# A change to a kernel

A Trainium2 kernel in raw Bass. Each change is traced through the code before it is run; then its result is given, and at the end why.

## The inputs

From the reference program:

~~~python
kernel_name = 'mk_sandwich_d2_jaxref_r8_1ccd9b'
~~~

The reference program's inputs, by name, type and shape:

~~~text
L0_attn_x: float32 [1, 1024, 256]
L0_attn_Wq: float32 [256, 256]
L0_attn_bq: float32 [256]
L0_attn_Bq: float32 [16, 256]
L0_attn_Aq: float32 [256, 16]
L0_attn_Wk: float32 [256, 256]
L0_attn_bk: float32 [256]
L0_attn_Bk: float32 [16, 256]
L0_attn_Ak: float32 [256, 16]
L0_attn_Wv: float32 [256, 256]
L0_attn_bv: float32 [256]
L0_attn_Bv: float32 [16, 256]
L0_attn_Av: float32 [256, 16]
L0_attn_Wo: float32 [256, 256]
L0_attn_bo: float32 [256]
L0_attn_Bo: float32 [16, 256]
L0_attn_Ao: float32 [256, 16]
L0_ffn_Wg: float32 [2, 256, 8]
L0_ffn_bg: float32 [2, 8]
L0_ffn_Wup: float32 [6, 256, 128]
L0_ffn_bup: float32 [6, 128]
L0_ffn_Wsw: float32 [6, 128, 128]
L0_ffn_bsw: float32 [6, 128]
L0_ffn_Wdn: float32 [6, 128, 256]
L0_ffn_bdn: float32 [6, 256]
L0_ffn_Wsu: float32 [256, 256]
L0_ffn_bsu: float32 [256]
L0_ffn_Wsa: float32 [128, 128]
L0_ffn_bsa: float32 [128]
L0_ffn_Wsd: float32 [256, 256]
L0_ffn_bsd: float32 [256]
L1_attn_Wq: float32 [256, 256]
L1_attn_Wk: float32 [256, 64]
L1_attn_Wv: float32 [256, 64]
L1_attn_Wo: float32 [256, 256]
L1_ffn_router_w: float32 [8, 256]
L1_ffn_gate_w: float32 [8, 512, 256]
L1_ffn_up_w: float32 [8, 512, 256]
L1_ffn_down_w: float32 [8, 256, 512]
~~~

## The kernel

This version passes the check below. Parts that the changes do not touch are left out, as marked.

~~~python
from contextlib import ExitStack
import numpy as np
import concourse.bass as bass
from concourse import mybir
F32 = mybir.dt.float32
F32R = mybir.dt.float32r
BF16 = mybir.dt.bfloat16
ALU = mybir.AluOpType
ACT = mybir.ActivationFunctionType
AX = mybir.AxisListType
P = 128
T = 1024
NT = T // P
HALF = 512
D = 256
NC = D // P
HEADS, HD = 16, 16
GROUPS, GH = 4, 4
PARTS = 3
Q_SLOT = [0, 0, 0, 1, 1, 2]
K_SLOT = [0, 1, 2, 0, 1, 0]
SLOTS = len(Q_SLOT)
KS = SLOTS * HD
KM = KS + PARTS
VW = HD + 1
BIG = -3.0e38
EPS = 1e-5
N0 = 8
E0 = 6
ROUNDS = 2
E1 = 8
I1 = 512 // P
# ... lines 33 to 38 stand in the diff
    with ctx:
        ctx.enter_context(nc.sbuf_tensor("arena", [P, ARENA], mybir.dt.uint8))
        build(nc, a, out, ctx)
def build(nc, a, out, ctx):
    K = 1024
    base = nc.sbuf_base - ARENA
    def sb(name, shape, dt, at):
        size = int(np.prod(shape[1:])) * (2 if dt == BF16 else 4)
        assert at % 32 == 0 and at + size <= ARENA, (name, at, size)
        return nc.alloc_sbuf_tensor_at(name, shape, dt, offset=base + at)
    A_, C_, D_, E_, F_, G_, H_, I_, J_ = (0, 24 * K, 56 * K, 80 * K, 96 * K, 105 * K, 129 * K, 177 * K, 189 * K)
    x_res = sb("x_res", [P, NT, D], F32, A_)
    xhi = sb("xhi", [P, NC, T], F32R, A_ + 8 * K)
# ... lines 52 to 57 stand in the diff
    rot = sb("rot", [P, 2, 2, HALF], F32, E_ + 8 * K)
    o_t = sb("o_t", [P, 2, HALF], F32, E_)
    attn = sb("attn", [P, NT, D], F32, E_ + 4 * K)
    vaug = sb("vaug", [P, NT, 288], F32, F_)
    pt = sb("pt", [P, 6, 2, HALF], F32, G_)
    wqkv_hi = sb("wqkv_hi", [P, 3, NC, D], F32R, G_)
    wqkv_lo = sb("wqkv_lo", [P, 3, NC, D], F32R, G_ + 6 * K)
# ... lines 65 to 74 left out
    ident_b = small("ident_b", [P, P], BF16)
# ... lines 76 to 78 left out
    mask_b = small("mask_b", [P, 2, P], BF16)
# ... lines 80 to 89 left out
    mx = small("mx", [P, 2, 16, 2], F32)
# ... lines 91 to 94 left out
    rden = small("rden", [P, 2, 4, GH], F32)
# ... lines 96 to 103 left out
    w_up_hi, w_up_lo = (sb(f"w_up_{i}", [P, N0, NC, P], F32R, H_ + 20 * K * j) for j, i in enumerate(("hi", "lo")))
    w_sw_hi, w_sw_lo = (sb(f"w_sw_{i}", [P, N0, P], F32R, H_ + 8 * K + 20 * K * j) for j, i in enumerate(("hi", "lo")))
    w_dn_hi, w_dn_lo = (sb(f"w_dn_{i}", [P, N0, D], F32R, H_ + 12 * K + 20 * K * j) for j, i in enumerate(("hi", "lo")))
    wg_sb = small("wg_sb", [P, ROUNDS, NC, 8], F32)
    res_t = sb("res_t", [P, NC, T], F32, C_)
    xc_t = sb("xc_t", [P, NC, T], F32, C_ + 8 * K)
    wb0 = sb("wb0", [P, 2, E0, HALF], F32, C_ + 16 * K)
# ... lines 111 to 126 left out
    w1q_hi, w1q_lo = (sb(f"w1q_{i}", [P, 2, NC, D], F32R, G_ + 6784 * j) for j, i in enumerate(("hi", "lo")))
    w1k_hi, w1k_lo = (sb(f"w1k_{i}", [P, 2, NC, P], F32R, G_ + 4096 + 6784 * j) for j, i in enumerate(("hi", "lo")))
    w1v_hi, w1v_lo = (sb(f"w1v_{i}", [P, NC, 64], F32R, G_ + 6144 + 6784 * j) for j, i in enumerate(("hi", "lo")))
    rope = sb("rope", [P, 2, T], F32, G_ + 14 * K)
    w1 = [[sb(f"w1_{n}{b}", [P, 3, 1024], F32R, H_ + 24 * K * b + 12 * K * j) for j, n in enumerate(("hi", "lo"))]
          for b in range(2)]
    raw1 = [stage, sb("stage2", [P, 3072], F32, D_)]
    wb1 = sb("wb1", [P, E1, T], F32, C_)
# ... lines 135 to 150 left out
    PS = ctx.enter_context(nc.psum_tensor("PS", [P, 8, HALF], F32))
    sems = {}
    def sem(name):
        assert name not in sems, name
        sems[name] = ctx.enter_context(nc.semaphore(name))
        return sems[name]
    class Stage:
# ... lines 158 to 173 left out
    scr_q = nc.dram_tensor("scr_q", [2, PARTS, P, T], BF16).ap()
    scr_k = nc.dram_tensor("scr_k", [2, PARTS, P, T], BF16).ap()
# ... lines 176 to 183 left out
    class Start(Stage):
# ... lines 185 to 208 left out
            for m in range(4):
                for c in range(NC):
                    mm = pe.matmul(PS[:, 4 + m, D * c:D * c + D], lora[:, 1, m, P * c:P * c + P], lora[:, 0, m, :],
                                   start=True, stop=True)
                mm.then_inc(s_lora, 1)
        @staticmethod
        def gpsimd(pool):
# ... lines 216 to 221 stand in the diff
        y = sem("norm_done_by_act")
        y_dve = sem("norm_done_by_dve")
        norms = act_tiles = dve_tiles = 0
        def __init__(self, act_tiles):
            self.stat0, self.pool0, self.y0 = 2 * NT * Norm.norms, 2 * POWER_STEPS * Norm.norms, Norm.act_tiles
            self.y0_dve = Norm.dve_tiles
            Norm.norms += 1
            Norm.act_tiles += act_tiles
            Norm.dve_tiles += NT - act_tiles
# ... lines 231 to 252 left out
        def apply_dve(self, dve, hf, src, dst):
            dve.wait_ge(self.step, self.pool0 + POWER_STEPS * hf + 2)
            for t in range(4 * hf, 4 * hf + 4):
                dve.tensor_scalar(dst(t), src(t), mv[:, t, 0:1], rstd[:, t:t + 1], ALU.subtract, ALU.mult)\
                   .then_inc(self.y_dve, 1)
    def norms(tag, work, src=None, wait_src=None, wait_x=None, transposed=True, keep=None,
              split_later=False):
# ... lines 260 to 271 stand in the diff
                    for hf in range(2):
                        wait_src(dve, hf)
                        post.moments(dve, hf, src)
                for hf in range(2):
                    if src:
                        for t in range(4 * hf, 4 * hf + 4):
                            dve.wait_ge(post.y, post.y0 + t + 1)
                            dve.tensor_tensor(x_res[:, t, :], x_res[:, t, :], work[:, t, :], ALU.add).then_inc(s_new, 1)
                        dve.wait_ge(s_new, 4 * hf + 4)
# ... lines 281 to 283 left out
                        pre.moments(dve, hf, lambda t: x_res[:, t, :])
                if transposed:
                    pre.apply_dve(dve, 1, lambda t: x_res[:, t, :], lambda t: work[:, t, :])
                    if not split_later:
                        Norms.split(dve)
            @staticmethod
            def split(dve):
# ... lines 291 to 300 stand in the diff
                    if n:
                        for hf in range(2):
                            n.power(pool, hf)
            @staticmethod
            def tensor(pe):
                if transposed:
                    pe.wait_ge(s_id, 16)
                    for hf in range(2):
                        if hf == 0:
                            pe.wait_ge(pre.y, pre.y0 + 4)
                        else:
                            pe.wait_ge(pre.y_dve, pre.y0_dve + 4)
                        for c in range(NC):
# ... lines 314 to 320 stand in the diff
                    for hf in range(2):
                        post.apply(act, hf, src, lambda t: work[:, t, :])
                if transposed:
                    if wait_x:
                        wait_x(act, 0)
                    pre.apply(act, 0, lambda t: x_res[:, t, :], lambda t: work[:, t, :])
# ... lines 327 to 339 stand in the diff
    def bank_tile(t):
        return PS[:, 4 + t // 2, D * (t % 2):D * (t % 2) + D]
    xn = sb("xn", [P, NT, D], F32, G_ + 12 * K)
    pre0 = norms("pre0", xn, wait_x=lambda eng, hf: eng.wait_ge(s_x[hf], 16), split_later=True)
    s_weff = sem("w_eff")
    s_whi = sem("w_eff_hi")
    s_wlo = sem("w_eff_lo")
    def w0(m, lo):
        if m == 3:
            return wo_lo if lo else wo_hi
        return (wqkv_lo if lo else wqkv_hi)[:, m, :, :]
    class Weights0(Stage):
        @staticmethod
        def vector(dve):
# ... lines 354 to 358 left out
            pre0.split(dve)
            for m in range(4):
                dve.wait_ge(s_whi, m + 1)
                dve.tensor_tensor(w0(m, 1)[:], weff[:, m, :, :], w0(m, 0)[:].bitcast(F32), ALU.subtract)\
                   .then_inc(s_wlo, 1)
        @staticmethod
        def scalar(act):
            for m in range(4):
                act.wait_ge(s_weff, m + 1)
                act.activation(w0(m, 0)[:], weff[:, m, :, :], ACT.Copy).then_inc(s_whi, 1)
    class Constants(Stage):
        @staticmethod
        def gpsimd(pool):
# ... lines 372 to 375 left out
            pool.memset(ka[0][96:99, :, :], 1.0).then_inc(s_cst_b, 1)
            pool.wait_ge(s_cst_b, 3)
            pool.memset(ka[1][96:99, :, :], 1.0).then_inc(s_cst_b, 1)
# ... lines 379 to 381 left out
            pool.tensor_copy(ident_b[:], ident[:]).then_inc(s_cst_b, 1)
            pool.wait_ge(s_cst_b, 5)
            pool.tensor_copy(mask_b[:], mask_raw[:]).then_inc(s_cst_b, 1)
# ... lines 385 to 389 left out
            pool.tensor_tensor(bo_st[32:64, :], bo_b[32:64, :], bo_st[32:64, :].bitcast(F32), ALU.subtract)\
                .then_inc(s_cst_b, 1)
    stages.append(pre0)
# ... lines 393 to 402 left out
    def split_parts(tag, units):
        s_f = sem(tag + "_f32")
        s_p1, s_d, s_p2, s_p3 = (sem(tag + x) for x in ("_part1", "_rest", "_part2", "_part3"))
        class Split:
            f, p1, d, p2, p3 = s_f, s_p1, s_d, s_p2, s_p3
            @staticmethod
            def free(eng, n):
                if n >= 2:
                    eng.wait_ge(s_p1, n - 1)
                    eng.wait_ge(s_d, n - 1)
            @staticmethod
            def act_first(act, n):
                dst, hf = units[n]
                act.wait_ge(s_f, n + 1)
                act.activation(dst[:, 0, HALF * hf:HALF * hf + HALF], qf[:, n % 2, :], ACT.Copy).then_inc(s_p1, 1)
            @staticmethod
            def act_second(act, n):
                dst, hf = units[n]
                act.wait_ge(s_d, n + 1)
                act.activation(dst[:, 1, HALF * hf:HALF * hf + HALF], qd[:, n % 2, :], ACT.Copy).then_inc(s_p2, 1)
# ... lines 423 to 429 left out
            def dve_first(dve, n):
                dst, hf = units[n]
                Split.dve_free(dve, n)
                dve.tensor_tensor(qd[:, n % 2, :], qf[:, n % 2, :], dst[:, 0, HALF * hf:HALF * hf + HALF],
                                  ALU.subtract).then_inc(s_d, 1)
            @staticmethod
            def dve_second(dve, n):
                dst, hf = units[n]
                dve.wait_ge(s_p2, n + 1)
                dve.wait_ge(s_d, n + 1)
                dve.tensor_tensor(dst[:, 2, HALF * hf:HALF * hf + HALF], qd[:, n % 2, :],
                                  dst[:, 1, HALF * hf:HALF * hf + HALF], ALU.subtract).then_inc(s_p3, 1)
# ... lines 442 to 445 left out
    s_v0 = sem("v0_product")
    s_vaug0 = sem("v0_ready")
    s_scr0 = [sem(f"qk0_in_scratch{m}") for m in range(2)]
    def store_parts0(sp, m):
        for op, scr in enumerate((scr_q, scr_k)):
            sp.wait_ge(split0.p3, 4 * m + 2 * op + 2)
            sp.dma_start(scr[m].rearrange("s p t -> p s t"), parts[2 * m + op][:]).then_inc(s_scr0[m], 16)
    class Project0(Stage):
        @staticmethod
# ... lines 455 to 461 stand in the diff
                product(pe, PS[:, 4 + n % 2, :],
                        lambda c: wqkv_hi[:, op, c, P * m:P * m + P], lambda c: wqkv_lo[:, op, c, P * m:P * m + P],
                        lambda c: xhi[:, c, h], lambda c: xlo[:, c, h], NC).then_inc(s_qk0, 1)
            for n in range(NT):
                t = slice(P * n, P * n + P)
                if n >= 4:
                    pe.wait_ge(s_vaug0, n - 3)
                product(pe, PS[:, (6, 7, 2, 3)[n % 4], 0:D], lambda c: xhi[:, c, t], lambda c: xlo[:, c, t],
# ... lines 470 to 481 left out
        def vector(dve):
            for n, (op, m, hf) in enumerate(units0):
                split0.dve_free(dve, n)
                dve.scalar_tensor_tensor(qd[:, n % 2, :], PS[:, 4 + n % 2, :], bqk[:, op, m:m + 1],
                                         parts[2 * m + op][:, 0, HALF * hf:HALF * hf + HALF], ALU.add, ALU.subtract)\
# ... lines 487 to 491 left out
            for n in range(NT):
                dve.wait_ge(s_v0, n + 1)
                dve.tensor_tensor(vaug[:, n, 0:HEADS * VW].rearrange("p (h w) -> p h w", w=VW)[:, :, 0:HD],
                                  PS[:, (6, 7, 2, 3)[n % 4], 0:D].rearrange("p (h w) -> p h w", w=HD),
                                  bv_b[:].rearrange("p (h w) -> p h w", w=HD), ALU.add).then_inc(s_vaug0, 1)
# ... lines 497 to 500 left out
    def attention(tag, causal, s_scr, scr_count, v_ready, kv_heads, store_rest, extra_pool=None):
        units = [(g, qh) for g in range(GROUPS) for qh in range(2)]
        steps, tstart = [], []
        for u, (g, qh) in enumerate(units):
            tstart.append(len(steps))
            for kt in range(4 * (qh + 1) if causal else NT):
                steps.append((u, kt, max(0, P * kt - HALF * qh) if causal else 0))
        tstart.append(len(steps))
        NS = len(steps)
        tiles, send = [], []
        for u, (g, qh) in enumerate(units):
            for hl in range(GH):
                for qt in range(4):
                    keys = P * (4 * qh + qt + 1) if causal else T
                    for kh in range(-(-keys // HALF)):
                        tiles.append((u, hl, qt, kh, min(HALF, keys - HALF * kh)))
            send.append(len(tiles))
        assert len(tiles) == 4 * NS
        n_kh = [1 if causal and qh == 0 else 2 for g, qh in units]
        s_s = sem(tag + "_scores")
        s_max = sem(tag + "_tile_max")
# ... lines 522 to 524 left out
        s_nmT = sem(tag + "_max_transposed")
        s_nmE = sem(tag + "_max_evacuated")
        s_nmR = [sem(f"{tag}_max_rows{i}") for i in range(2)]
        s_T = sem(tag + "_scoresT")
        s_e = sem(tag + "_exp")
        s_pv = sem(tag + "_pv")
        s_oE = sem(tag + "_out_evacuated")
# ... lines 532 to 559 stand in the diff
            attn_ready = s_at
            pv = s_pv
            n_steps = NS
            @staticmethod
            def sync(sp):
# ... lines 565 to 586 stand in the diff
                    if v >= 2:
                        pool.wait_ge(s_nmT, v - 1)
                    k = NM * v
                    pool.tensor_copy(nmp[:, b, 0, :], nmd[:, b, :]).then_inc(s_nm, 1)
                    pool.wait_ge(s_nm, k + 1)
                    pool.tensor_tensor(nmf[:, b, :], nmd[:, b, :], nmp[:, b, 0, :], ALU.subtract).then_inc(s_nm, 1)
                    pool.wait_ge(s_nm, k + 2)
                    pool.tensor_copy(nmp[:, b, 1, :], nmf[:, b, :]).then_inc(s_nm, 1)
                    pool.wait_ge(s_nm, k + 3)
                    pool.tensor_tensor(nmp[:, b, 2, :], nmf[:, b, :], nmp[:, b, 1, :], ALU.subtract).then_inc(s_nm, 1)
                    if extra_pool:
                        extra_pool(pool, v)
            @staticmethod
            def tensor(pe):
                misc = [None]
                def misc_free():
                    if misc[0]:
                        pe.wait_ge(*misc[0])
# ... lines 605 to 620 stand in the diff
                    pe.wait_ge(s_nm, NM * v + NM)
                    pe.transpose(PS[0:48, 7, 0:64].bitcast(BF16), nmp[:, v % 2, :, :].rearrange("p s r -> p (s r)"),
                                 ident_b[:]).then_inc(s_nmT, 1)
                    misc[0] = (s_nmE, v + 1)
                def out_tiles(v):
                    misc_free()
                    pe.wait_ge(s_oE, v + 1)
# ... lines 628 to 631 left out
                def pv(s):
                    u, kt, q0 = steps[s]
                    g, qh = units[u]
                    pe.wait_ge(s_e, 2 * s + 2)
                    if kt == 0 and u >= 1:
                        pe.wait_ge(s_oE, u)
                    last = s == tstart[u + 1] - 1
                    for hl in range(GH):
                        w = VW * (g if k_once else GH * g + hl)
                        m = pe.matmul(PS[32 * hl:32 * hl + 32, 6, q0:HALF], vaug[:, kt, w:w + 32],
                                      pt[:, (2 * s + hl // 2) % 6, hl % 2, q0:HALF], start=kt == 0, stop=last)
                    m.then_inc(s_pv, 1)
                pe.wait_ge(s_cst_b, CONSTS)
# ... lines 645 to 653 stand in the diff
                            while done < send[v]:
                                s_tile(done)
                                done += 1
                            max_rows(v)
                        if s == tstart[v + 1] + 2:
                            out_tiles(v)
                    if s < NS:
                        u, kt, q0 = steps[s]
                        g, qh = units[u]
                        if s == tstart[u]:
                            pe.wait_ge(s_nmR[u % 2], 48 * (u // 2 + 1))
                        for pr in range(2):
                            pair = 2 * s + pr
                            if pair >= 2:
                                pe.wait_ge(s_e, pair - 1)
                            for hl in (2 * pr, 2 * pr + 1):
# ... lines 670 to 676 stand in the diff
                            m.then_inc(s_T, 1)
                            for _ in range(1):
                                if done < tiles_before(s + 1):
                                    s_tile(done)
                                    done += 1
                    if 1 <= s <= NS:
                        pv(s - 1)
                    if s < NS:
                        while done < tiles_before(s + 1):
                            s_tile(done)
                            done += 1
                    assert s < NS or done == len(tiles)
            @staticmethod
            def scalar(act):
                def max_evac(v):
# ... lines 692 to 694 left out
                    act.activation(nmt[:, v % 2, :], PS[0:48, 7, 0:64].bitcast(BF16), ACT.Copy).then_inc(s_nmE, 1)
                max_evac(0)
                for s in range(NS + 1):
                    for v in range(1, len(units)):
                        if s == max(1, tstart[v] - 3):
                            max_evac(v)
                    if s < NS:
                        q0 = steps[s][2]
                        for pr in range(2):
# ... lines 704 to 707 left out
                            act.activation(pt[:, pair % 6, :, q0:HALF], PS[:, 2 + 2 * pr:4 + 2 * pr, q0:HALF],
                                           ACT.Exp, scale=0.25).then_inc(s_e, 1)
                    for v in range(len(units)):
                        if s == tstart[v + 1]:
# ... lines 712 to 714 left out
                            act.activation(o_t[:, v % 2, :], PS[:, 6, :], ACT.Copy).then_inc(s_oE, 1)
            @staticmethod
            def vector(dve):
                def normalise(v):
                    g, qh = units[v]
# ... lines 720 to 723 left out
                    dve.reciprocal(rden[:, v % 2, :, :], o[:, :, :, HD]).then_inc(s_rd, 1)
                    dve.wait_ge(s_rd, v + 1)
                    dve.tensor_tensor(attn[:, 4 * qh:4 * qh + 4, GH * HD * g:GH * HD * (g + 1)]
                                      .rearrange("p t (h w) -> p t h w", w=HD), o[:, :, :, 0:HD],
                                      rden[:, v % 2, :, :].unsqueeze(3).broadcast_to([P, 4, GH, HD]), ALU.mult).then_inc(s_at, 1)
                todo = list(range(len(units)))
                for i in range(len(tiles)):
                    u, hl, qt, kh, w = tiles[i]
                    while todo and i >= tiles_before(tstart[todo[0] + 1] + 3) and tiles_before(tstart[todo[0] + 1] + 3) < len(tiles):
                        normalise(todo.pop(0))
# ... lines 734 to 740 stand in the diff
                        if u >= 2:
                            dve.wait_ge(s_nm, NM * (u - 2) + 2)
                        dve.tensor_reduce(nmd[:, u % 2, :], mx[:, u % 2, :, 0:n_kh[u]], AX.X, ALU.max, negate=True)\
                           .then_inc(s_neg, 1)
                while todo:
# ... lines 746 to 754 stand in the diff
            @staticmethod
            def tensor(pe):
                for hf in range(2):
                    pe.wait_ge(att.attn_ready, 7 + hf)
                    for c in range(NC):
# ... lines 760 to 770 stand in the diff
                        m = pe.matmul(bank_tile(n), sel[:, 0, :], bias[:], start=False, stop=True)
                    m.then_inc(s_o, 1)
            @staticmethod
# ... lines 774 to 788 stand in the diff
    up_raw = stage[:, 0:2048]
    CH = 512
    def flat(t):
        v = t[:]
        while v.ndim > 2:
            v = v.rearrange("p a b -> p (a b)") if v.ndim == 3 else v.rearrange("p a b c -> p (a b c)")
        return v
# ... lines 796 to 805 left out
    def split_f0(pool, v):
# ... lines 807 to 809 left out
        for n in range(2 * (v - 1), min(2 * v, len(f0_chunks))):
            piece, raw, hi, lo = f0_chunks[n]
# ... lines 812 to 815 left out
            pool.tensor_copy(hi, raw).then_inc(s_wf, 1)
            pool.wait_ge(s_wf, 2 * n + 1)
            pool.tensor_tensor(lo, raw, hi.bitcast(F32), ALU.subtract).then_inc(s_wf, 1)
# ... lines 819 to 827 left out
    post0 = pre_f0 = norms("to_f0", work0, bank_tile, lambda dve, hf: dve.wait_ge(out0.ready, 4 * hf + 4), keep=res_t)
# ... lines 829 to 840 left out
    class Steps:
        def __init__(self, s, at=0):
            self.sem, self.at = s, at
        def wait(self, eng, k):
            self.at += k
            eng.wait_ge(self.sem, self.at)
    def stack_weights(dve, step, w, st):
        dve.tensor_copy(st[:, :, 0:8], w[:]).then_inc(step.sem, 1)
        step.wait(dve, 1)
        dve.tensor_tensor(st[:, :, 32:40], w[:], st[:, :, 0:8].bitcast(F32), ALU.subtract).then_inc(step.sem, 1)
# ... lines 851 to 892 left out
    class Ffn0(Stage):
# ... lines 894 to 897 left out
        def tensor(pe):
            def gate(q):
# ... lines 900 to 902 left out
                if q < 2:
                    pe.wait_ge(pre_f0.kept, 2 * q + 2)
# ... lines 905 to 920 left out
                pe.wait_ge(s_gE, q + 1)
                if e:
                    pe.wait_ge(s_wbe, n)
                pe.matmul(PS[:, 7, :], sel[:, e, :], wt0[:, q % 2, :], start=True, stop=True).then_inc(s_wbm, 1)
            def up(k):
                q, n = divmod(k, N0)
# ... lines 927 to 933 stand in the diff
                    pe.wait_ge(s_g, k - 3)
                else:
                    pe.wait_ge(pre_f0.kept, k + 1)
                h = slice(HALF * hf, HALF * hf + HALF)
                product(pe, PS[:, k % 4, :], lambda c: w_up_hi[:, n, c, :], lambda c: w_up_lo[:, n, c, :],
                        lambda c: xhi[:, c, h], lambda c: xlo[:, c, h], NC).then_inc(s_up, 1)
# ... lines 940 to 980 left out
        def scalar(act):
            def keep_spread(k, first):
                for q in range(NQ):
                    for e in range(first, E0, 2):
                        if k == spread_slot(q, e):
# ... lines 986 to 988 left out
                            act.activation(wb0[:, q % 2, e, :], PS[:, 7, :], ACT.Copy).then_inc(s_wbe, 1)
            for k in range(NK0 + ULAG):
                for q in range(NQ):
                    if k == rows_slot(q):
# ... lines 993 to 995 left out
                        act.activation(wt0[:, q % 2, :], PS[0:96, 7, :], ACT.Copy).then_inc(s_gE, 1)
# ... lines 997 to 1006 left out
                if FLAG <= k <= NK0 + FLAG - 1:
# ... lines 1008 to 1011 left out
                    act.activation(g_hi[:, j % 3, :], f_g[:, j % 2, :], ACT.Copy).then_inc(s_ghi, 1)
# ... lines 1013 to 1020 left out
                if q is not None and q < 2:
                    for c in range(NC):
                        act.wait_ge(s_acc, 2 * q + c + 1)
                        act.activation(xhi[:, c, HALF * (q % 2):HALF * (q % 2) + HALF],
                                       xc_t[:, c, HALF * (q % 2):HALF * (q % 2) + HALF], ACT.Copy).then_inc(s_xh, 1)
        @staticmethod
        def vector(dve):
# ... lines 1028 to 1030 left out
            dve.tensor_tensor(bst[64:96, :], bst_raw[64:96, :], bst[64:96, :].bitcast(F32), ALU.subtract)\
               .then_inc(s_f0c, 1)
            dve.wait_ge(s_f0c, 3)
            def gate(q, part):
# ... lines 1035 to 1038 left out
                if part == 0:
# ... lines 1040 to 1045 left out
                    dve.tensor_reduce(g_m[:], gl[:], AX.X, ALU.max).then_inc(s_gs, 1)
                    dve.wait_ge(s_gs, at + 2)
                    dve.tensor_tensor(g_w[:], gl[:], g_m[:].unsqueeze(2).broadcast_to([P, 4, 8]), ALU.subtract)\
# ... lines 1049 to 1051 left out
                elif part == 1:
# ... lines 1053 to 1058 left out
                    dve.tensor_reduce(g_rank[:], g_gt[:], AX.X, ALU.add).then_inc(s_gs, 1)
                elif part == 2:
# ... lines 1061 to 1064 left out
                    dve.tensor_reduce(g_m[:], g_w[:], AX.X, ALU.add).then_inc(s_gs, 1)
# ... lines 1066 to 1072 left out
                    dve.tensor_tensor(wst[:, :, 32:40], gl[:], wst[:, :, 0:8].bitcast(F32), ALU.subtract).then_inc(s_gs, 1)
                    dve.tensor_copy(wst[:, :, 64:72], wst[:, :, 0:8].bitcast(F32)).then_inc(s_gs, 1)
            for k in range(NK0 + ULAG + 1):
                q = sum_slot(k - 1)
                if q is not None:
                    hf = q % 2
                    dve.wait_ge(s_dn, N0 * (q + 1))
                    if q == 0:
                        dve.wait_ge(pre_f0.kept, 4)
# ... lines 1082 to 1085 left out
                if FLAG <= k <= NK0 + FLAG - 1:
# ... lines 1087 to 1102 left out
                    dve.tensor_tensor(g_lo[:, j % 3, :], f_g[:, j % 2, :], g_hi[:, j % 3, :].bitcast(F32), ALU.subtract)\
                       .then_inc(s_glo, 1)
                if k < NK0:
# ... lines 1106 to 1108 left out
                    dve.scalar_tensor_tensor(h_lo[:, k % 2, :], PS[:, k % 4, :], b_up[:, k % N0:k % N0 + 1],
                                             h_hi[:, k % 2, :].bitcast(F32), ALU.add, ALU.subtract).then_inc(s_hlo, 1)
                q = sum_slot(k - 1)
                if q is not None and q < 2:
                    hf = q % 2
                    for c in range(NC):
                        h = slice(HALF * hf, HALF * hf + HALF)
                        dve.wait_ge(s_xh, 2 * q + c + 1)
                        dve.tensor_tensor(xlo[:, c, h], xc_t[:, c, h], xhi[:, c, h].bitcast(F32), ALU.subtract)\
# ... lines 1118 to 1160 left out
    for hi, lo, n in A1:
        for c in range(0, n, 512):
            w = min(512, n - c)
            a1_chunks.append((at, w, hi[:, c:c + w], lo[:, c:c + w]))
# ... lines 1165 to 1173 left out
    def attn1_hi(dve, n):
        c, w, hi, lo = a1_chunks[n]
# ... lines 1176 to 1178 left out
        dve.tensor_copy(hi, stage[:, c:c + w]).then_inc(s_a1h, 1)
    def attn1_lo(pool, n):
        c, w, hi, lo = a1_chunks[n]
        pool.wait_ge(s_a1h, n + 1)
        pool.tensor_tensor(lo, stage[:, c:c + w], hi.bitcast(F32), ALU.subtract).then_inc(s_a1, 1)
    def tokens_again(tag, src_t, wait_src):
        s_t = sem(tag + "_back")
        class Back(Stage):
            ready = s_t
            @staticmethod
            def tensor(pe):
                for t in range(NT):
# ... lines 1191 to 1195 left out
                    m.then_inc(s_t, 1)
        return Back
    if UPTO >= 2:
# ... lines 1199 to 1202 left out
        post_f0 = pre1 = norms("to_attn1", work_f0, bank_tile, lambda dve, hf: dve.wait_ge(back0.ready, 4 * hf + 4))
# ... lines 1204 to 1213 left out
    s_a1c = sem("attn1_constants")
    def store_parts1(sp, m):
        for i, (scr, n) in enumerate(((scr_q, 2), (scr_k, 4)) if m == 0 else ((scr_q, 6),)):
            sp.wait_ge(split1.p3, n)
            sp.dma_start(scr[m].rearrange("s p t -> p s t"), parts[2 * m + i][:]).then_inc(s_scr1[m], 16)
    class Project1(Stage):
        @staticmethod
# ... lines 1221 to 1227 stand in the diff
                for r in range(2):
                    if op == "q":
                        hi, lo = (lambda c: w1q_hi[:, r, c, P * m:P * m + P]), (lambda c: w1q_lo[:, r, c, P * m:P * m + P])
                    else:
                        hi, lo = (lambda c: w1k_hi[:, r, c, :]), (lambda c: w1k_lo[:, r, c, :])
                    mm = product(pe, PS[:, 4 + 2 * (n % 2) + r, :], hi, lo, lambda c: xhi[:, c, h], lambda c: xlo[:, c, h], NC)
                mm.then_inc(s_qk1, 1)
            for n in range(NT):
                t = slice(P * n, P * n + P)
                mm = product(pe, PS[:, 2, 64 * n:64 * n + 64], lambda c: xhi[:, c, t], lambda c: xlo[:, c, t],
# ... lines 1238 to 1247 left out
        def gpsimd(pool):
# ... lines 1249 to 1251 left out
            pool.memset(ka[0][96:99, :, :], 1.0).then_inc(s_a1c, 1)
# ... lines 1253 to 1259 left out
        def vector(dve):
# ... lines 1261 to 1278 left out
            dve.tensor_copy(vaug[:, :, 0:GROUPS * VW].rearrange("p t (h w) -> p t h w", w=VW)[:, :, :, 0:HD],
                            PS[:, 2, :].rearrange("p (t h w) -> p t h w", t=NT, w=HD)).then_inc(s_vaug1, 1)
# ... lines 1281 to 1286 left out
    def load_expert(eng, e):
        if e >= 2:
            eng.wait_ge(s_w1l, 3 * (e - 1))
        eng.dma_start(raw1[e % 2][:], a["w_f1"][e]).then_inc(s_w1_ld[e % 2], 16)
    def split_hi(eng, e, piece, on_scalar):
        c = slice(1024 * piece, 1024 * piece + 1024)
        if piece == 0:
            eng.wait_ge(s_w1_ld[e % 2], 16 * (e // 2 + 1))
        src, dst = raw1[e % 2][:, c], w1[e % 2][0][:, piece, :]
        if on_scalar:
            eng.activation(dst, src, ACT.Copy).then_inc(s_w1h, 1)
        else:
            eng.tensor_copy(dst, src).then_inc(s_w1h, 1)
    def split_lo(pool, e, piece):
        c = slice(1024 * piece, 1024 * piece + 1024)
        pool.wait_ge(s_w1h, 3 * e + piece + 1)
        pool.tensor_tensor(w1[e % 2][1][:, piece, :], raw1[e % 2][:, c], w1[e % 2][0][:, piece, :].bitcast(F32),
                           ALU.subtract).then_inc(s_w1l, 1)
# ... lines 1305 to 1315 left out
    if UPTO >= 3:
        stages.append(Project1)
        att1 = attention("att1", True, s_scr1, (32, 16), lambda pe: pe.wait_ge(s_vaug1, 1), GROUPS, store_parts1, early_experts)
# ... lines 1319 to 1322 left out
        post1 = pre_f1 = norms("to_f1", work1, bank_tile, lambda dve, hf: dve.wait_ge(out1.ready, 4 * hf + 4), keep=x1_t)
# ... lines 1324 to 1345 left out
    class Router(Stage):
# ... lines 1347 to 1351 left out
        def tensor(pe):
            pe.wait_ge(s_rwl, 16)
            pe.wait_ge(pre_f1.kept, 4)
            for t in range(NT):
                for c in range(NC):
                    m = pe.matmul(PS[:, 4, 8 * t:8 * t + 8], x1_t[:, c, P * t:P * t + P], rw_sb[:, c, :],
# ... lines 1358 to 1364 stand in the diff
                m.then_inc(s_rT, 1)
            for n in range(2 * E1):
                e, hf = divmod(n, 2)
                pe.wait_ge(s_rE, hf + 1)
                if n >= 4:
                    k = (n - 4) // 2 + 1
# ... lines 1371 to 1374 left out
        def scalar(act):
            act.wait_ge(s_rs, 3)
            act.activation(r_e[:], r_x[:], ACT.Exp).then_inc(s_rs, 1)
            for hf in range(2):
                act.wait_ge(s_rT, hf + 1)
                act.activation(wt1[:, HALF * hf:HALF * hf + HALF], PS[0:96, 5 + hf, :], ACT.Copy).then_inc(s_rE, 1)
            for n in range(0, 2 * E1, 2):
                act.wait_ge(s_w1m, n + 1)
                act.activation(wb1[:, n // 2, 0:HALF], PS[:, n % 4, :], ACT.Copy).then_inc(s_w1a, 1)
        @staticmethod
        def vector(dve):
# ... lines 1386 to 1390 left out
            dve.tensor_reduce(r_m[:], r_l[:], AX.X, ALU.max).then_inc(s_rs, 1)
            st.wait(dve, 1)
            dve.tensor_tensor(r_x[:], r_l[:], r_m[:].unsqueeze(2).broadcast_to([P, NT, 8]), ALU.subtract)\
               .then_inc(s_rs, 1)
            st.wait(dve, 2)
            dve.tensor_reduce(r_m[:], r_e[:], AX.X, ALU.add).then_inc(s_rs, 1)
# ... lines 1397 to 1405 left out
            dve.tensor_reduce(r_x[:], r_gt[:], AX.X, ALU.add).then_inc(s_rs, 1)
# ... lines 1407 to 1415 left out
    class Ffn1(Stage):
        @staticmethod
        def tensor(pe):
            def gate_up(k):
# ... lines 1420 to 1424 left out
                hi, lo = w1[e % 2]
                for j, (s_done, bank, s_used) in enumerate(((s_ga, 4, s_f1s), (s_u, 6, s_f1g))):
# ... lines 1427 to 1432 left out
                    product(pe, PS[:, bank + k % 2, :], lambda c: hi[:, j, 512 * c + P * i:512 * c + P * i + P],
                            lambda c: lo[:, j, 512 * c + P * i:512 * c + P * i + P],
                            lambda c: xhi[:, c, h], lambda c: xlo[:, c, h], NC).then_inc(s_done, 1)
            def down(k):
                e, r = divmod(k, 2 * I1)
                hf, i = divmod(r, I1)
                hi, lo = w1[e % 2]
                pe.wait_ge(s_f1l, k + 1)
                for m in range(NC):
                    mm = product(pe, PS[:, 2 * hf + m, :], lambda c: hi[:, 2, D * i + P * m:D * i + P * m + P],
                                 lambda c: lo[:, 2, D * i + P * m:D * i + P * m + P],
# ... lines 1444 to 1452 left out
        def scalar(act):
            for k in range(NK1 + 1):
# ... lines 1455 to 1459 left out
                if k >= 1:
# ... lines 1461 to 1464 left out
                    act.activation(m_ghi[:, j % 3, :], m_g[:, j % 2, :], ACT.Copy).then_inc(s_f1h, 1)
# ... lines 1466 to 1470 left out
            for hf in range(2):
                act.wait_ge(s_f1d, NK1 - (I1 if hf == 0 else 0))
                act.activation(y1_t[:, 0, HALF * hf:HALF * hf + HALF], PS[:, 2 * hf, :], ACT.Copy).then_inc(s_y1, 1)
                act.activation(y1_t[:, 1, HALF * hf:HALF * hf + HALF], PS[:, 2 * hf + 1, :], ACT.Copy).then_inc(s_y1, 1)
        @staticmethod
        def vector(dve):
            for k in range(NK1):
# ... lines 1478 to 1486 left out
                dve.tensor_tensor(m_glo[:, k % 3, :], m_g[:, k % 2, :], m_ghi[:, k % 3, :].bitcast(F32), ALU.subtract)\
# ... lines 1488 to 1516 left out
    class Store(Stage):
# ... lines 1518 to 1527 left out
    def _(sp):
# ... lines 1529 to 1531 left out
    def _(pool):
# ... lines 1533 to 1535 left out
    def _(act):
# ... lines 1537 to 1539 left out
    def _(dve):
# ... lines 1541 to 1543 left out
    def _(pe):
        for stage_of in stages:
            stage_of.tensor(pe)
def host(inputs):
# ... lines 1548 to 1581 left out
    turn = np.arange(D) // HD * HD + (np.arange(D) + HD // 2) % HD
# ... lines 1583 to 1586 left out
    inv = np.power(np.float32(10000), (np.float32(-2) * np.arange(HD // 2, dtype=np.float32) / np.float32(HD)))
    ang = np.arange(T, dtype=np.float32)[:, None] * inv[None].astype(np.float32)
    cos, sin = np.tile(np.cos(ang), (1, 2)).T, np.tile(np.sin(ang), (1, 2)).T
    sin = np.concatenate([-sin[:HD // 2], sin[HD // 2:]])
    d["rope"] = np.stack([np.tile(cos, (P // HD, 1)), np.tile(sin, (P // HD, 1))], 1).astype(np.float32)
# ... lines 1592 to 1608 left out
~~~

## The check

Each version is built for the chip and then run in the instruction-level simulator with its race detector on. The run must end, and the outputs must be finite and agree with the reference within bounds. A version can fail by a data race, a semaphore race, a deadlock, NaN or inf, wrong values, a read of memory that it has not written, or a refusal by the build. The simulator fills memory that was never written with NaN and refuses most reads of bytes that still belong to an earlier tile. The race detector takes semaphore waits and drains, with what follows from them, as order. Queue order serves between TensorE's matmuls and transposes, except in the row-tile case below; on another engine it does not order a compute instruction's write after an earlier compute instruction's read, whatever the distance. It also counts as data races, when nothing orders them, two engines on one PSUM bank and 32-partition quadrant, reads included; two matmuls from different row tiles of one tiling mode into one bank and quadrant; and two Pool instructions in which different Q7 cores both read or both write the same 16 partitions, the cores being counted from each operand's start partition. A wait on an engine's compute instruction covers its earlier compute instructions. Most reads of SBUF or PSUM bytes last written under another tensor's name are refused, padding included.

## Change 1, to the kernel above

~~~diff
--- before.py
+++ after.py
@@ -33,6 +33,8 @@
 TOP_P = 0.9
 ARENA = 212480
 UPTO = 4
+AHEAD = 5
+EARLY = 14
 LEAD = 12
 def program(nc, a, out):
     ctx = ExitStack()
@@ -52,6 +54,7 @@
     xlo = sb("xlo", [P, NC, T], F32R, A_ + 16 * K)
     qa = [sb(f"qa{i}", [P, 2, GH, HALF], BF16, C_ + 8 * K * i) for i in range(2)]
     ka = [sb(f"ka{i}", [P, GH, T], BF16, C_ + 16 * K + 8 * K * i) for i in range(2)]
+    qa2 = sb("qa2", [P, 2, GH, HALF], BF16, C_ + 24 * K)
     parts = [sb(f"parts{i}", [P, PARTS, T], BF16, D_ + 6 * K * i) for i in range(4)]
     qf = sb("qf", [P, 2, HALF], F32, E_)
     qd = sb("qd", [P, 2, HALF], F32, E_ + 4 * K)
@@ -216,6 +219,14 @@
             pool.memset(mhalf[:], -0.5).then_inc(s_cst_b, 1)
     stages.append(Start)
     POWER_STEPS = 4
+    class Turned:
+        t = sem("features_transposed")
+        hi = sem("features_hi")
+        lo = sem("features_lo")
+        count = 0
+        def __init__(self):
+            self.base = 2 * NC * Turned.count
+            Turned.count += 1
     class Norm:
         stat = sem("norm_stats")
         step = sem("norm_power")
@@ -260,12 +271,10 @@
         post = Norm(NT) if src else None
         pre = Norm(NT // 2) if transposed else None
         s_new = sem(tag + "_x")
-        s_t = sem(tag + "_transposed") if transposed else None
-        s_hi = sem(tag + "_hi") if transposed else None
-        s_lo = sem(tag + "_lo") if transposed else None
+        turned = Turned() if transposed else None
         s_keep = sem(tag + "_kept") if keep else None
         class Norms(Stage):
-            x, hi, lo, kept = s_new, s_hi, s_lo, s_keep
+            x, features, kept = s_new, turned, s_keep
             @staticmethod
             def vector(dve):
                 if src:
@@ -291,10 +300,10 @@
                 for hf in range(2 if transposed else 0):
                     for c in range(NC):
                         k = 2 * hf + c
-                        dve.wait_ge(s_hi, k + 1)
+                        dve.wait_ge(turned.hi, turned.base + k + 1)
                         dve.tensor_tensor(xlo[:, c, HALF * hf:HALF * hf + HALF], PS[:, k, :],
                                           xhi[:, c, HALF * hf:HALF * hf + HALF].bitcast(F32), ALU.subtract)\
-                           .then_inc(s_lo, 1)
+                           .then_inc(turned.lo, 1)
             @staticmethod
             def gpsimd(pool):
                 for n in (post, pre):
@@ -314,7 +323,7 @@
                             for i in range(4):
                                 m = pe.transpose(PS[:, 2 * hf + c, P * i:P * i + P],
                                                  work[:, 4 * hf + i, P * c:P * c + P], ident[:])
-                            m.then_inc(s_t, 1)
+                            m.then_inc(turned.t, 1)
             @staticmethod
             def scalar(act):
                 if src:
@@ -327,13 +336,13 @@
                     for hf in range(2):
                         for k in (2 * hf, 2 * hf + 1):
                             c = k % 2
-                            act.wait_ge(s_t, k + 1)
+                            act.wait_ge(turned.t, turned.base + k + 1)
                             act.activation(xhi[:, c, HALF * hf:HALF * hf + HALF], PS[:, k, :], ACT.Copy)\
-                               .then_inc(s_hi, 1)
+                               .then_inc(turned.hi, 1)
                         if keep:
                             for k in (2 * hf, 2 * hf + 1):
                                 c = k % 2
-                                act.wait_ge(s_lo, k + 1)
+                                act.wait_ge(turned.lo, turned.base + k + 1)
                                 act.activation(keep[:, c, HALF * hf:HALF * hf + HALF], PS[:, k, :], ACT.Copy)\
                                    .then_inc(s_keep, 1)
         return Norms
@@ -455,7 +464,7 @@
         def tensor(pe):
             pe.wait_ge(s_wlo, 3)
             for n, (op, m, hf) in enumerate(units0):
-                pe.wait_ge(pre0.lo, 2 * hf + 2)
+                pe.wait_ge(pre0.features.lo, pre0.features.base + 2 * hf + 2)
                 if n >= 2:
                     pe.wait_ge(split0.d, n - 1)
                 h = slice(HALF * hf, HALF * hf + HALF)
@@ -532,28 +541,37 @@
         s_oT = sem(tag + "_out_transposed")
         s_rd = sem(tag + "_reciprocal")
         s_at = sem(tag + "_attn")
-        s_ld = [sem(f"{tag}_operands{i}") for i in range(2)]
         k_once = kv_heads == GROUPS
-        per_q, per_k = 2 * SLOTS * 16, SLOTS * 16
-        def operands(eng, g):
-            eng.wait_ge(s_ld[g % 2], (g // 2 + 1) * (per_q + (0 if k_once else per_k)) + (per_k if k_once else 0)
-                        if (not k_once or g % 2 == 0) else (g // 2 + 1) * per_q)
-            if k_once and g % 2 == 1:
-                eng.wait_ge(s_ld[0], per_q + per_k)
-        def load(sp, g):
+        qbuf = qa + [qa2] if k_once else qa
+        NB = len(qbuf)
+        s_k0 = sem(f"{tag}_keys_of_first")
+        s_k = [] if k_once else [sem(f"{tag}_keys{i}") for i in range(2)]
+        s_q = [[sem(f"{tag}_queries{i}_{qh}") for qh in range(2)] for i in range(NB)]
+        PER_LOAD = SLOTS * 16
+        def operands(eng, g, qh):
+            if k_once or g == 0:
+                eng.wait_ge(s_k0, PER_LOAD)
+            else:
+                eng.wait_ge(s_k[g % 2], PER_LOAD * ((g + 1) // 2))
+            eng.wait_ge(s_q[g % NB][qh], PER_LOAD * (g // NB + 1))
+        def load_q(eng, g):
             m, off = g // 2, 64 * (g % 2)
-            for i in range(SLOTS):
-                for qh in range(2):
-                    sp.dma_start(qa[g % 2][HD * i:HD * i + HD, qh, :, :],
-                                 scr_q[m, Q_SLOT[i], off:off + 64, HALF * qh:HALF * qh + HALF]
-                                 .rearrange("(h d) t -> d h t", h=GH)).then_inc(s_ld[g % 2], 16)
+            for qh in range(2):
+                for i in range(SLOTS):
+                    eng.dma_start(qbuf[g % NB][HD * i:HD * i + HD, qh, :, :],
+                                  scr_q[m, Q_SLOT[i], off:off + 64, HALF * qh:HALF * qh + HALF]
+                                  .rearrange("(h d) t -> d h t", h=GH)).then_inc(s_q[g % NB][qh], 16)
+        def load_k(eng, g):
+            m, off = g // 2, 64 * (g % 2)
             if not k_once or g == 0:
                 for i in range(SLOTS):
-                    sp.dma_start(ka[g % 2][HD * i:HD * i + HD, :, :],
-                                 scr_k[m, K_SLOT[i], off:off + 64, :].rearrange("(h d) t -> d h t", h=GH))\
-                      .then_inc(s_ld[g % 2], 16)
+                    eng.dma_start(ka[g % 2][HD * i:HD * i + HD, :, :],
+                                  scr_k[m, K_SLOT[i], off:off + 64, :].rearrange("(h d) t -> d h t", h=GH))\
+                       .then_inc(s_k[g % 2] if g else s_k0, 16)
         def kop(g, hl):
             return (ka[0], g) if k_once else (ka[g % 2], hl)
+        def s_banks(i):
+            return 6 if i < send[0] + EARLY else 2
         def tiles_before(s):
             return min(len(tiles), 4 * (s + LEAD))
         class Att(Stage):
@@ -565,22 +583,29 @@
                 def scratch(m):
                     sp.wait_ge(s_scr[m], scr_count[m])
                 scratch(0)
-                load(sp, 0)
+                load_q(sp, 0)
                 store_rest(sp, 1)
-                load(sp, 1)
+                load_k(sp, 1)
+                load_q(sp, 1)
+                if NB == 3:
+                    scratch(1)
+                    load_q(sp, 2)
                 for v in range(len(units)):
                     g, qh = units[v]
                     sp.wait_ge(s_nmE, v + 1)
                     for p in range(PARTS):
-                        sp.dma_start(qa[g % 2][KS + p:KS + p + 1, qh, :, :].rearrange("p h c -> p (h c)")
+                        sp.dma_start(qbuf[g % NB][KS + p:KS + p + 1, qh, :, :].rearrange("p h c -> p (h c)")
                                      .rearrange("p (r c) -> p r c", c=P),
                                      nmt[16 * p:16 * p + 16, v % 2, :]).then_inc(s_nmR[v % 2], 16)
-                    if qh == 0 and 1 <= g <= 2:
+                    if qh == 0 and 1 <= g <= GROUPS - NB:
                         scratch(1)
                         sp.wait_ge(s_T, 2 * tstart[2 * g])
-                        load(sp, g + 1)
+                        load_k(sp, g + NB - 1)
+                        load_q(sp, g + NB - 1)
             @staticmethod
             def gpsimd(pool):
+                pool.wait_ge(s_scr[0], scr_count[0])
+                load_k(pool, 0)
                 for v in range(len(units)):
                     b = v % 2
                     pool.wait_ge(s_neg, v + 1)
@@ -605,16 +630,16 @@
                 def s_tile(i):
                     u, hl, qt, kh, w = tiles[i]
                     g, qh = units[u]
-                    if i == 0 or units[tiles[i - 1][0]][0] != g:
-                        operands(pe, g)
-                    if i >= 2:
-                        pe.wait_ge(s_max, i - 1)
+                    if i == 0 or tiles[i - 1][0] != u:
+                        operands(pe, g, qh)
+                    if i >= s_banks(i):
+                        pe.wait_ge(s_max, i + 1 - s_banks(i))
                     kb, kx = kop(g, hl)
                     diag = causal and HALF * kh + w == P * (4 * qh + qt + 1)
-                    m = pe.matmul(PS[:, i % 2, 0:w], qa[g % 2][0:KS, qh, hl, P * qt:P * qt + P],
+                    m = pe.matmul(PS[:, i % s_banks(i), 0:w], qbuf[g % NB][0:KS, qh, hl, P * qt:P * qt + P],
                                   kb[0:KS, kx, HALF * kh:HALF * kh + w], start=True, stop=not diag)
                     if diag:
-                        m = pe.matmul(PS[:, i % 2, w - P:w], ident_b[:], mask_b[:, 0, :], start=False, stop=True)
+                        m = pe.matmul(PS[:, i % s_banks(i), w - P:w], ident_b[:], mask_b[:, 0, :], start=False, stop=True)
                     m.then_inc(s_s, 1)
                 def max_rows(v):
                     misc_free()
@@ -645,9 +670,13 @@
                 first = send[0]
                 for i in range(first):
                     s_tile(i)
+                for i in range(first, first + EARLY):
+                    if i == first + AHEAD:
+                        max_rows(0)
+                    s_tile(i)
+                done = first + EARLY
                 v_ready(pe)
-                done = first
-                max_rows(0)
+                pe.wait_ge(s_max, done)
                 for s in range(NS + 4):
                     for v in range(len(units)):
                         if v >= 1 and s == max(1, tstart[v] - 3):
@@ -670,7 +699,7 @@
                                 kb, kx = kop(g, hl)
                                 diag = causal and P * kt >= HALF * qh
                                 m = pe.matmul(PS[:, 2 + hl, q0:HALF], kb[0:KM, kx, P * kt:P * kt + P],
-                                              qa[g % 2][0:KM, qh, hl, q0:HALF], start=True, stop=not diag)
+                                              qbuf[g % NB][0:KM, qh, hl, q0:HALF], start=True, stop=not diag)
                                 if diag:
                                     m = pe.matmul(PS[:, 2 + hl, q0:q0 + P], ident_b[:], mask_b[:, 1, :],
                                                   start=False, stop=True)
@@ -734,7 +763,7 @@
                     dve.wait_ge(s_s, i + 1)
                     if hl == 0 and qt == 0 and kh == 0 and u >= 2:
                         dve.wait_ge(s_neg, u - 1)
-                    dve.tensor_reduce(mx[:, u % 2, 4 * hl + qt, kh:kh + 1], PS[:, i % 2, 0:w], AX.X, ALU.max)\
+                    dve.tensor_reduce(mx[:, u % 2, 4 * hl + qt, kh:kh + 1], PS[:, i % s_banks(i), 0:w], AX.X, ALU.max)\
                        .then_inc(s_max, 1)
                     if i + 1 == send[u]:
                         dve.wait_ge(s_max, i + 1)
@@ -746,9 +775,7 @@
                     normalise(todo.pop(0))
         return Att
     def out_projection(tag, att, wo_ready, bias):
-        s_t = sem(tag + "_transposed")
-        s_hi = sem(tag + "_hi")
-        s_lo = sem(tag + "_lo")
+        turned = Turned()
         s_o = sem(tag + "_product")
         class Out(Stage):
             ready = s_o
@@ -760,11 +787,11 @@
                         for i in range(4):
                             m = pe.transpose(PS[:, 2 * hf + c, P * i:P * i + P],
                                              attn[:, 4 * hf + i, P * c:P * c + P], ident[:])
-                        m.then_inc(s_t, 1)
+                        m.then_inc(turned.t, 1)
                 wo_ready(pe)
                 for n in range(NT):
                     t = slice(P * n, P * n + P)
-                    pe.wait_ge(s_lo, 2 * (n // 4) + 2)
+                    pe.wait_ge(turned.lo, turned.base + 2 * (n // 4) + 2)
                     m = product(pe, bank_tile(n), lambda c: xhi[:, c, t], lambda c: xlo[:, c, t],
                                 lambda c: wo_hi[:, c, :], lambda c: wo_lo[:, c, :], NC, stop=bias is None)
                     if bias is not None:
@@ -774,15 +801,15 @@
             def scalar(act):
                 for k in range(4):
                     hf, c = divmod(k, 2)
-                    act.wait_ge(s_t, k + 1)
-                    act.activation(xhi[:, c, HALF * hf:HALF * hf + HALF], PS[:, k, :], ACT.Copy).then_inc(s_hi, 1)
+                    act.wait_ge(turned.t, turned.base + k + 1)
+                    act.activation(xhi[:, c, HALF * hf:HALF * hf + HALF], PS[:, k, :], ACT.Copy).then_inc(turned.hi, 1)
             @staticmethod
             def vector(dve):
                 for k in range(4):
                     hf, c = divmod(k, 2)
-                    dve.wait_ge(s_hi, k + 1)
+                    dve.wait_ge(turned.hi, turned.base + k + 1)
                     dve.tensor_tensor(xlo[:, c, HALF * hf:HALF * hf + HALF], PS[:, k, :],
-                                      xhi[:, c, HALF * hf:HALF * hf + HALF].bitcast(F32), ALU.subtract).then_inc(s_lo, 1)
+                                      xhi[:, c, HALF * hf:HALF * hf + HALF].bitcast(F32), ALU.subtract).then_inc(turned.lo, 1)
         return Out
     s_wf_ld = [sem(f"ffn0_weights_loaded{i}") for i in range(2)]
     s_wf = sem("ffn0_weights_split")
@@ -927,7 +954,7 @@
                 hf = q % 2
                 if n == 0:
                     if q < 2:
-                        pe.wait_ge(pre_f0.lo, 2 * hf + 2)
+                        pe.wait_ge(pre_f0.features.lo, pre_f0.features.base + 2 * hf + 2)
                     else:
                         pe.wait_ge(s_xl, 2 * (q - 1))
                 if k >= 4:
@@ -1221,7 +1248,7 @@
         def tensor(pe):
             pe.wait_ge(s_a1, len(a1_chunks))
             for n, (op, m, hf) in enumerate(units1):
-                pe.wait_ge(pre1.lo, 2 * hf + 2)
+                pe.wait_ge(pre1.features.lo, pre1.features.base + 2 * hf + 2)
                 if n >= 2:
                     pe.wait_ge(s_sin, n - 1)
                 h = slice(HALF * hf, HALF * hf + HALF)
@@ -1358,7 +1385,7 @@
                                   start=c == 0, stop=c == NC - 1)
             m.then_inc(s_rm, 1)
             pe.wait_ge(s_rs, RSTEPS)
-            pe.wait_ge(pre_f1.lo, 4)
+            pe.wait_ge(pre_f1.features.lo, pre_f1.features.base + 4)
             for hf in range(2):
                 for i in range(4):
                     m = pe.transpose(PS[0:96, 5 + hf, P * i:P * i + P], wst1[:, 4 * hf + i, :].bitcast(F32), ident[:])
~~~

### Trace

1. The diff, hunk by hunk.
- Constants `AHEAD = 5` and `EARLY = 14`.
- `qa2`, BF16 [P,2,4,512], 8 KiB at `C_ + 24 * K`.
- Class `Turned`: three shared semaphores with a `base` per use. `norms` moves to them in vector, tensor and scalar.
- `Project0` waits on `pre0.features.lo`.
- `attention`: `qbuf`, `NB`, semaphores `s_k0`, `s_k`, `s_q`, and split `load_q`/`load_k`. `s_banks` gives 6 banks for early score tiles and 2 after them.
- Att.sync is reordered, and `load_k(pool, 0)` goes to Pool.
- `s_tile` takes banks `i % s_banks(i)` and waits `s_max >= i + 1 - s_banks(i)`.
- The prologue adds 14 early tiles with `max_rows(0)` inside, then `v_ready`, then a wait for `s_max`.
- scoresT reads `qbuf`, and the max reduction reads the new bank.
- `out_projection`, Ffn0, Project1 and Router move to the shared counts.

2. Shared feature counts. Each use adds `2 * NC` = 4. Its increments are k=0..3 from one engine per semaphore: PE on `t`, ACT on `hi`, DVE on `lo`. The first use waits 1..4 from base 0, the second 5..8 from base 4, and a later one continues the same way. Could another use meet a wait early? A later use's transposes follow the earlier use on PE, and its features depend on them. The printed stage flow is pre0, out0, to_f0, to_attn1, out1, to_f1. `out0` is named in the wait lambda of to_f0, but its construction line is left out. The printed parts show no clash.

3. `qa2` bytes. C_ is 24 KiB, so `qa2` spans 48 to 56 KiB, exactly `ka[1]`, and D_ starts at 56 KiB. With `k_once`, `kop` always returns `ka[0]`. Rows 0:96 of `qa2` come from six 16-row loads, and rows 96:99 from the three `nmt` copies. KM is 99, so every row read is written under the name `qa2`. This closes.

4. Load counts. PER_LOAD = 6*16 = 96. For att0, NB=2.
- Keys: g=0 uses `s_k0` at 96. g=1 waits `s_k[1]` >= 96, g=2 `s_k[0]` >= 96 (its only earlier load went to `s_k0`), g=3 `s_k[1]` >= 192.
- Queries: g=0 waits 96 and g=2 waits 192, per half.
- Refills run at g=1 and g=2 and load 2 and 3.

For att1, NB=3: groups 0, 1, 2 are loaded at first, and the refill at g=1 loads 3 into buffer 0. Its wait is 96*(3//3+1) = 192. Each refill follows `s_T >= 2*tstart[2g]`. PE completes matmuls in order, so the earlier group's score tiles are done too. The counts agree.

5. Pool's load of `ka[0]`. Pool waits `s_scr[0] >= scr_count[0]` before the DMA reads the scratch, and that is the full completion count of the stores. Its readers wait `s_k0 >= 96`. SP issues the stores and does not wait on Pool's load, so no cycle arises. A plain DMA is legal from GpSimd.

6. Tile ring within the prologue. att0: send[0] = 4*4*2 = 32, so i=0..45 use six banks. i=6 waits `s_max >= 1`, i=45 waits 40. att1: send[0] = 16, so i=0..29 use six banks. Then `pe.wait_ge(s_max, done)` drains 46 or 30 before tile 46 or 30 returns to bank 0. Could the width change reuse a live bank? That drain closes it. `tiles_before(1)` = 52 exceeds `done`, so the loop continues cleanly. `max_rows(0)` at i=37 or 21 needs the DVE reduction of the first `send[0]` tiles, all issued already, so there is no deadlock.

7. Who used banks 2 to 5 before the prologue? In `Project0` the q/k products take banks 4 and 5. The V products take `(6, 7, 2, 3)[n % 4]`: n=4 bank 6, n=5 bank 7, n=6 bank 2, n=7 bank 3. PE waits `s_vaug0, n - 3`, so at n=7 it has seen only 4. Banks 4 and 5 are covered: `s_vaug0 >= 4` puts DVE past all its units, and the ACT reads belong to units DVE had to await. Banks 2 and 3 are not: DVE's reads for n=6 and n=7 are increments 7 and 8.

8. Does anything hold tile 2 back until those reads end? Tile 2 writes `PS[:, 2, 0:w]`. Since 2 < 6 there is no `s_max` wait. Before it stand `s_cst_b` and `operands(pe, 0, 0)`, which is `s_k0 >= 96` and `s_q[0][0] >= 96`. Those loads follow `s_scr0[0]`, whose stores wait `split0.p3` at 2 and 4, the m=0 units. DVE works through the units loop first and reaches the `vaug` loop after it. p3=4 therefore says nothing about `s_vaug0` 7 or 8. `v_ready(pe)`, the wait that holds V ready, now stands after tile 45. Formerly only banks 0 and 1 were written ahead of it, with banks 2 and up beginning in the step loop. Tile 2 in bank 2 and tile 3 in bank 3 are unordered with DVE's reads of V tiles 6 and 7.

9. Could a later wait cover it after all? `s_max >= 1` comes at tile 6, and that reduction follows the vaug reads on DVE, but tiles 2 and 3 have gone by then. The printed lines give no wait of Pool on V.

10. The same place in att1. Project1 puts all of V in `PS[:, 2, 64n:64n+64]`, and DVE copies it out with `s_vaug1`. `v_ready` is `pe.wait_ge(s_vaug1, 1)`, again after the early tiles. Stores for m=0 wait p3 values 2 and 4 of six units, so tile 2 again writes bank 2 without waiting for the copy.

11. The Trainium skill's PSUM page says that TensorE writing and VectorE reading one bank and quadrant together is a collision, and that it needs a semaphore by bank. Here all four quadrants of banks 2 and 3 are shared. Counts, loads and the `qa2` overlay close on the printed lines. The missing order is met first in att0, at tile 2 against V tile 6. It does not depend on timing for a detector that follows waits, so the forecast is a data race.

Verdict before the run: it fails with a data race (chance of passing: 8 in 100).

### Result

The version failed with a data race.

~~~text
PsumBankConflict: PSUM bank conflict (core 0): PE WRITE(PS) and the earlier DVE READ(PS) both use PSUM bank 2, partitions 0-31, and nothing orders them: the earlier instruction is DVE instruction #55 and engine PE is only synchronized with DVE instructions through #52.
Prior Instruction I-3100 : DVE TensorTensor wait:S[v0_product]>=7 out=[dt.float32@vaug_66_set+1728:[[2304, 128], [17, 16], [1, 16]]] in=[dt.float32@PS_set+1024:[[4096, 128], [1, 256]], dt.float32@bv_b_82_set:[[256, 128], [1, 256]]] op=AluOpType.add  update:S[v0_ready]++1
Current Instruction I-5619 :  PE Matmult out=[dt.float32@PS_set+1024:[[4096, 128], [1, 512]]] in=[dt.bfloat16@ka0_54_set:[[4096, 96], [1, 512]], dt.bfloat16@qa0_52_set+128:[[4096, 96], [1, 128]]] start_tensor_calc=True stop_tensor_calc=True tile_size=(128, 128) tile_position=(0, 0)  update:S[att0_scores]++1
~~~

## Trying a fix

Steps 7 and 8 found this fault. PE instruction I-5619 is tile 2 of `att0_scores` in bank 2; DVE instruction #55, I-3100, reads V tile 6 there. PE is ordered only through #52. `v_ready(pe)` must stand before tile 2, which also mends step 10's bank 2 in att1.

~~~diff
--- before.py
+++ after.py
@@ -670,4 +670,6 @@
                 first = send[0]
                 for i in range(first):
+                    if i == 2:
+                        v_ready(pe)
                     s_tile(i)
                 for i in range(first, first + EARLY):
@@ -676,5 +678,4 @@
                     s_tile(i)
                 done = first + EARLY
-                v_ready(pe)
                 pe.wait_ge(s_max, done)
                 for s in range(NS + 4):
~~~

Tiles 0 and 1 keep banks 0 and 1; every tile from bank 2 on now follows the V reads. The DVE work behind those reads needs no attention tile, so a deadlock is unlikely. No count changes. The remaining risk lies in att1: its banks 4 and 5 held unit 4's products, and the left-out DVE lines must read them before the V copy. A fault hidden in the new loads is also possible, but less likely than a pass. Chance of passing: 85 in 100.

The patched version passed the check.

The pass confirms that the order closes the reported pair, and it shows no second fault; the patched version was not run on a chip. The patch cures the fault and keeps the six banks. It gives up the overlap of tiles 2 and later with the last V reads. A wait before the first `s_tile` would also serve, holding tiles 0 and 1 too. The forecast's order of DVE reads in att1 guessed at left-out lines.

## Why change 1 failed

The rule is both the checker's and that of the Trainium skill's PSUM page: TensorE writing while VectorE reads one bank and quadrant is a collision, with wrong reads. Before the change only banks 0 and 1 were written ahead of `v_ready(pe)`, so it covered the V banks. An early tile could also overwrite V before it is read. A chip would be exposed, depending on timing; not run.

The trace in hindsight. The forecast before the run was right. Steps 7 and 8 decided it: the wait of 4 at n=7, V tile 6 in bank 2, and `v_ready(pe)` placed after the early tiles. Recounted and agreeing: send[0] 32 and 16, the drains at 46 and 30, the wait of 40 at i=45, 52 for `tiles_before(1)`, and the key and query counts.

Step 7's remark on ACT reads of banks 4 and 5 rests on left-out lines. Step 8 is wrong in a detail: before the change, `max_rows(0)` already wrote bank 7, after `v_ready(pe)` but ahead of the step loop, so banks 2 and up did not all begin in that loop. Step 10's att1 twin was not reached by the failing run, and it rests on left-out DVE lines, which place the V copy after all the units' parts. In the patched version `v_ready(pe)`, which there is `pe.wait_ge(s_vaug1, 1)`, precedes tile 2, the first to write bank 2, so that write follows the V copy in either case. The passing run also found no fault in the simulator with the shared feature counts, the `qa2` overlay and Pool's `ka[0]` load.

To carry over. When a change lets an early phase rotate over more PSUM banks, list the last accesses, reads and writes, that other engines make to each added bank in the previous stage. Check that the first write into the bank is ordered after them, by a wait or by what follows from one. A wait placed only before the phase that formerly owned the bank is too late.
